# Group normalisation, softmax-gated mix of eight 3x3 convolutions, plus residual

A Trainium2 kernel in raw Bass, and a series of changes to it. Each change is traced through the code, then its result is given.

The kernel takes eight images two at a time, so a partition holds one channel of one image of the pair, and it runs four rounds of 18 tiles of 128 pixel pairs. The vector engine computes the group statistics, the set weights and the seeds in PSUM; the scalar and gpsimd engines build fp16 heads and tails of four transformed input points (for the first round the vector engine makes the tails and two of the points); the tensor engine multiplies them with the transformed kernels into three rotating PSUM bank pairs. The vector engine weights the eight sets and halves them, and gpsimd finishes the sum, adds bias and the input, and leaves the result to a DMA; in the last tile of the last round the vector engine finishes the sum itself. While round n runs, its tiles also carry the preparation of round n + 1. Every order between engines rests on counting semaphores such as `half_done`, `seeded`, `prep` and `t_done`, several of which are raised beforehand by memsets.

## The inputs

The reference program's inputs, by name, type and shape:

~~~text
x: float32 [8, 64, 48, 48]
L0_conv_coupler_w: float32 [8, 64, 1, 1]
L0_conv_coupler_b: float32 [8]
L0_conv_weight: float32 [64, 64, 8, 3, 3]
L0_conv_bias: float32 [64]
~~~

## The kernel

This version passes the check below.

~~~python
from contextlib import ExitStack
from concourse import mybir
F32 = mybir.dt.float32
F16 = mybir.dt.float16
I32 = mybir.dt.int32
ALU = mybir.AluOpType
ACT = mybir.ActivationFunctionType
AX = mybir.AxisListType
P = 128
IMAGES, C, H, W = 8, 64, 48, 48
SETS, K = 8, 3
HW = H * W
ROUNDS = IMAGES // 2
PW = W // 2
PAIRS = H * PW
TPI = PAIRS // P
TILES = 2 * TPI
PADDED = (H + 2) * PW
N = SETS * C
POINTS = (1, 2, 0, 3)
NP = len(POINTS)
CHUNK = 384
CHUNKS = HW // CHUNK
LOADS = 3
EPS = 1e-5
X_SCALE = 512.0
W_TOP = 2.0 ** 14
TINY = 2.0 ** -100
W_TAILS_OF_POINT = ((3, 3), (5, 5), (7, 8), (9, 10))
PIX = 2 * TILES
LOOK = 2
SETS_OF_BANKS = 3
WARM_SMALL = (28, 34)
WARM_WIDE = (15, 14)
W_STEPS = 8
PREP_CHAIN = 16
F_PARTS = 4
BIAS_TILES = 3
BIAS_PARTS = TPI // BIAS_TILES
TAIL_PARTS = 2
POINTS_AT = (5, 6, 8, 9)
HEADS_AT = (8, 9, 12, 13)
TAILS_TILE = (7, 8, 11, 12)
EDGES_AT = 10
LOAD_AT = 14
def program(nc, x, x_pix, weight, bias, coupler_w, coupler_b, matrices, out):
    with ExitStack() as ctx:
        def sb(name, shape, dt=F32):
            return ctx.enter_context(nc.sbuf_tensor(name, shape, dt))
        def sem(name):
            return ctx.enter_context(nc.semaphore(name))
        w_raw = sb("w_raw", [P, K, K, N])
        w_sum = sb("w_sum", [P, K, N])
        w_pts = sb("w_pts", [P, 2, K, N])
        w_head = sb("w_head", [P, NP, K, N], F16)
        w_tail = sb("w_tail", [P, NP, 2, N], F16)
        w_max_part = sb("w_max_part", [P, K])
        w_max = sb("w_max", [P, 2])
        tiny = sb("tiny", [P, 2])
        magnitude = sb("magnitude", [P, 2])
        inverse = sb("inverse", [P, 2])
        scale = sb("scale", [P, 2])
        half_scale = sb("half_scale", [P, 2])
        minus_half_scale = sb("minus_half_scale", [P, 2])
        undo = sb("undo", [P, 2])
        ones = sb("ones", [P, P])
        ones_exp = sb("ones_exp", [1, 1])
        cw_pair = sb("cw_pair", [P, 2, SETS])
        cw_pts = sb("cw_pts", [P, 2, 3, 2 * SETS], F16)
        cb_all = sb("cb_all", [P, SETS])
        bias_all = sb("bias_all", [P, C])
        mats = sb("mats", [P, 2, P])
        mean_mat, diff_mat = (mats[:, k, :] for k in range(2))
        minus_half = sb("minus_half", [P, 1])
        x_raw = sb("x_raw", [P, HW])
        stats = sb("stats", [P, CHUNKS, 6])
        mean_var = sb("mean_var", [P, 2])
        group = sb("group", [P, 3])
        mean = group[:, 0:1]
        twice_mean = sb("twice_mean", [P, 1])
        shift = sb("shift", [P, 1])
        diff_sq = sb("diff_sq", [P, 1])
        var_eps = sb("var_eps", [P, 1])
        rstd = sb("rstd", [P, 1])
        norm_scale = sb("norm_scale", [P, 1])
        v_pts = sb("v_pts", [P, NP, PAIRS])
        v_head = sb("v_head", [P, NP, PADDED], F16)
        v_tail = sb("v_tail", [P, NP, PADDED], F16)
        logit = sb("logit", [P, PIX, SETS])
        top = sb("top", [P, PIX])
        total = sb("total", [P, PIX])
        mix = sb("mix", [P, PIX, SETS])
        sel_next = sb("sel_next", [P, PIX * (SETS + 1)])
        sel_now = sb("sel_now", [P, PIX * (SETS + 1)])
        op = [sb(f"op{b}", [P, 2, NP, PADDED], F16) for b in range(2)]
        op_two = [sb(f"op_two{b}", [P, 2, PADDED], F16) for b in range(2)]
        m1_sb = sb("m1_sb", [P, LOOK, N])
        high = sb("high", [P, 2, SETS // 2, C])
        half = sb("half", [P, LOOK, 2, SETS // 2, C])
        quarter = sb("quarter", [P, 2, SETS // 4, C])
        mixed = sb("mixed", [P, 2, C])
        x_res = [sb(f"x_res{b}", [P, TPI, 2, C]) for b in range(2)]
        last_prod = sb("last_prod", [P, 2, SETS, C])
        last_quarter = sb("last_quarter", [P, 2, SETS // 4, C])
        last_mixed = sb("last_mixed", [P, 2, C])
        bias_part = sb("bias_part", [P, BIAS_TILES * 2, C])
        y_out = [sb(f"y_out{b}", [P, TPI, 2, C]) for b in range(2)]
        pair = [ctx.enter_context(nc.psum_tensor(f"pair{s}", [P, 2, N], F32)) for s in range(SETS_OF_BANKS)]
        side = ctx.enter_context(nc.psum_tensor("side", [P, N], F32))
        w_bank = ctx.enter_context(nc.psum_tensor("w_bank", [P, N], F32))
        logit_ps = side[:, 0:PIX * SETS]
        group_ps = side[:, PIX * SETS:PIX * SETS + 3]
        mats_loaded = sem("mats_loaded")
        small_loaded = sem("small_loaded")
        w_low = [sem(f"w_low{r}") for r in range(K)]
        w_high = [sem(f"w_high{r}") for r in range(K)]
        ready = sem("ready")
        cleared = sem("cleared")
        w_bounds = sem("w_bounds")
        w_chain = sem("w_chain")
        w_added = sem("w_added")
        w_sums = sem("w_sums")
        w_point1 = sem("w_point1")
        w_point2 = sem("w_point2")
        w_heads = [sem(f"w_heads{k}") for k in range(NP)]
        w_tails = sem("w_tails")
        w_minus = sem("w_minus")
        c_heads = sem("c_heads")
        c_tails = sem("c_tails")
        x_loaded = [sem(f"x_loaded{k}") for k in range(LOADS)]
        x_ahead = sem("x_ahead")
        prep = sem("prep")
        group_done = sem("group_done")
        rstd_done = sem("rstd_done")
        twice_done = sem("twice_done")
        bounds_set = sem("bounds_set")
        scale_ready = sem("scale_ready")
        v_done = sem("v_done")
        v_first = [sem(f"v_first{k}") for k in range(NP)]
        v_scaled = sem("v_scaled")
        edge_done = sem("edge_done")
        h_done = sem("h_done")
        t_done = sem("t_done")
        logit_done = sem("logit_done")
        exp_done = sem("exp_done")
        sel_done = sem("sel_done")
        sel_copied = sem("sel_copied")
        ops_in = [[sem(f"ops_in{b}_{g}") for g in range(2)] for b in range(2)]
        m1_done = sem("m1_done")
        m2_done = sem("m2_done")
        m1_copied = sem("m1_copied")
        seeded = sem("seeded")
        y_done = sem("y_done")
        low_done = sem("low_done")
        high_done = sem("high_done")
        half_done = sem("half_done")
        half_used = sem("half_used")
        mixed_done = sem("mixed_done")
        out_done = sem("out_done")
        xres_in = [sem(f"xres_in{b}") for b in range(2)]
        bias_done = sem("bias_done")
        xb_done = sem("xb_done")
        last_steps = [sem(f"last_steps{a}") for a in range(2)]
        stored = [sem(f"stored{b}") for b in range(2)]
        x_pair = x.rearrange("(n b) c h w -> n (b c) (h w)", b=2)
        x_pix_v = x_pix.rearrange("(n b) t p k -> n b p t k", b=2)
        out_v = out.rearrange("(n b) t p k -> n b p t k", b=2)
        sel_now_parts, sel_next_parts = ((sel[:, 0:PIX * SETS].rearrange("p (q s) -> p q s", s=SETS),
                                          sel[:, PIX * SETS:PIX * (SETS + 1)]) for sel in (sel_now, sel_next))
        sel_w, sel_sum = sel_now_parts
        def spread(ap, n):
            return ap.unsqueeze(2).to_broadcast([P, ap.shape[1], n])
        def point_operands(k, rows=slice(0, H)):
            even, odd = (x_raw[:, :].rearrange("p (h w a) -> p h w a", w=PW, a=2)[:, rows, :, a] for a in range(2))
            v_rows = v_pts[:, k, :].rearrange("p (h w) -> p h w", w=PW)[:, rows, :]
            return ((v_rows, even, odd),
                    (v_rows, odd, even),
                    (v_rows[:, :, 1:PW], odd[:, :, 0:PW - 1], odd[:, :, 1:PW]),
                    (v_rows[:, :, 0:PW - 1], even[:, :, 1:PW], even[:, :, 0:PW - 1]))[k]
        def x_part(m, k):
            cols = slice(k * (HW // LOADS), (k + 1) * (HW // LOADS))
            return x_raw[:, cols], x_pair[m, :, cols]
        block = ctx.enter_context(nc.Block())
        @block.sync
        def _(sp):
            def wait(signal, value):
                sp.wait_ge(signal, value)
                sp.nop(nofuse=True)
            def fill_ops(b, g, m):
                lo, pts = C * b, slice(2 * g, 2 * g + 2)
                heads = v_head[lo:lo + C, pts, :]
                wait(h_done, m * NP + 2 * g + 2)
                sp.dma_start(op[b][0:C, :, pts, :], heads.unsqueeze(1).to_broadcast([C, 2, 2, PADDED])) \
                    .then_inc(ops_in[b][g], 16)
                sp.dma_start(op[b][C:P, 1, pts, 0:PAIRS], heads[:, :, PW:PW + PAIRS]).then_inc(ops_in[b][g], 16)
                if g == 0:
                    sp.dma_start(op_two[b][C:P, :, :], v_head[lo:lo + C, 1, :].unsqueeze(1).to_broadcast([C, 2, PADDED])) \
                        .then_inc(ops_in[b][g], 16)
                else:
                    sp.dma_start(op_two[b][0:C, :, :], heads).then_inc(ops_in[b][g], 16)
                wait(t_done, m * NP + 2 * g + 2)
                sp.dma_start(op[b][C:P, 0, pts, :], v_tail[lo:lo + C, pts, :]).then_inc(ops_in[b][g], 16)
            def load_res(b, n):
                sp.dma_start(x_res[b].rearrange("p t a c -> p t (a c)"), x_pix_v[n, b, :, :, :]).then_inc(xres_in[b], 16)
            def last_store():
                sp.dma_start(out_v[ROUNDS - 1, 1, :, TPI - 1, :],
                             y_out[1][:, TPI - 1, :, :].rearrange("p a c -> p (a c)")).then_inc(stored[1], 16)
            def store(b, n, t0, t1):
                wait(out_done, n * TILES + b * TPI + t1 + 1)
                sp.dma_start(out_v[n, b, :, t0:t1, :],
                             y_out[b][:, t0:t1, :, :].rearrange("p t a c -> p t (a c)")).then_inc(stored[b], 16)
            for k in range(LOADS):
                sp.dma_start(*x_part(0, k)).then_inc(x_loaded[k], 16)
            sp.dma_start(mats[:, :, :], matrices).then_inc(mats_loaded, 16)
            for half_p, loaded in ((0, w_low), (1, w_high)):
                for r in range(K):
                    sp.dma_start(w_raw[C * half_p:C * half_p + C, r, :, :].rearrange("p b n -> p (b n)"),
                                 weight[:, r, :]).then_inc(loaded[r], 16)
            fill_ops(0, 0, 0)
            fill_ops(0, 1, 0)
            load_res(0, 0)
            def round_(n, more):
                wait(half_done, n * TILES + SETS_OF_BANKS)
                wait(out_done, n * TILES + 1)
                load_res(1, n)
                fill_ops(1, 0, n)
                fill_ops(1, 1, n)
                store(0, n, 0, TPI)
                if more:
                    load_res(0, n + 1)
                    wait(half_done, n * TILES + TPI + SETS_OF_BANKS)
                    fill_ops(0, 0, n + 1)
                    fill_ops(0, 1, n + 1)
                    store(1, n, 0, TPI)
                else:
                    store(1, n, 0, TPI - 2)
                    store(1, n, TPI - 2, TPI - 1)
                    for a in range(2):
                        wait(last_steps[a], 5)
                    last_store()
            with sp.Fori(0, ROUNDS - 1) as n:
                round_(n, True)
            round_(ROUNDS - 1, False)
            wait(stored[0], 16 * (ROUNDS + 1))
            wait(stored[1], 16 * (ROUNDS + 3))
        @block.tensor
        def _(pe):
            def group_sums(m):
                if not isinstance(m, int) or m:
                    pe.wait_ge(prep, m * PREP_CHAIN)
                pe.wait_ge(prep, m * PREP_CHAIN + 2)
                nc.tensor.matmul(group_ps[:, 0:2], mean_mat[:, :], mean_var[:, :], start=True, stop=True)
                nc.tensor.matmul(group_ps[:, 2:3], diff_mat[:, :], mean_var[:, 0:1], start=True, stop=True) \
                    .then_inc(group_done, 1)
            def logits(m):
                pe.wait_ge(t_done, m * NP + 2)
                lg = logit_ps.rearrange("p (b t a s) -> p t a b s", b=2, t=TPI, a=2)
                for t in range(TPI):
                    at = slice(PW + t * P, PW + (t + 1) * P)
                    parts = [(v, k, c) for k in range(2) for v, c in ((v_head, 0), (v_head, 1), (v_tail, 0))]
                    for n, (v, k, c) in enumerate(parts):
                        last = nc.tensor.matmul(lg[:, t, :, :, :], v[:, k, at], cw_pts[:, c, 1 - k:3 - k, :],
                                                start=n == 0, stop=n == len(parts) - 1)
                last.then_inc(logit_done, 1)
            def point(b, j, t, dst, fresh, first=False):
                at = t * P
                for r in range(K):
                    if first and (j == 0 or r == 0):
                        pe.wait_ge(w_heads[j], r + 1)
                    nc.tensor.matmul(dst, op[b][:, 0, j, at + r * PW:at + r * PW + P], w_head[:, j, r, :],
                                     start=fresh and r == 0, stop=False, skip_group_check=True)
                if first:
                    pe.wait_ge(w_tails, W_TAILS_OF_POINT[j][0])
                    if j == 3:
                        pe.wait_ge(w_minus, 1)
                after = slice(at + 2 * PW, at + 2 * PW + P)
                if j != 1:
                    nc.tensor.matmul(dst, op[b][:, 0, j, after] if j == 0 else op_two[b][:, j - 2, after], w_tail[:, j, 1, :],
                                     start=False, stop=False, skip_group_check=True)
                if first:
                    pe.wait_ge(w_tails, W_TAILS_OF_POINT[j][1])
                return nc.tensor.matmul(dst, op[b][:, 1, j, at:at + P], w_tail[:, j, 0, :],
                                        start=False, stop=True, skip_group_check=True)
            def first_point(i, a, n, first=False):
                b, t = i // TPI, i % TPI
                pe.wait_ge(half_done, n * TILES + i + 1)
                point(b, a, t, pair[i % SETS_OF_BANKS][:, a, :], True, first).then_inc((m1_done, m2_done)[a], 1)
            def first_points(i, n):
                if i % TPI == 0:
                    pe.wait_ge(ops_in[i // TPI][0], (n + 1) * 16 * F_PARTS)
                for a in range(2):
                    first_point(i, a, n)
            def last_points(i, n):
                b, t, s = i // TPI, i % TPI, i % SETS_OF_BANKS
                if t == 0:
                    pe.wait_ge(ops_in[b][1], (n + 1) * 16 * F_PARTS)
                for a in range(2):
                    pe.wait_ge(seeded, n * 2 * TILES + 2 * i + a + 1 + 2 * LOOK)
                    point(b, 2 + a, t, pair[s][:, a, :], False, i == 0).then_inc(y_done, 1)
            def round_(n, more):
                for i in range(TILES):
                    last_points(i, n)
                    if 0 < i < TILES - 2:
                        first_points(i + 2, n)
                    elif i >= TILES - 2 and more:
                        first_points(i + 2 - TILES, n + 1)
                    if more and i == 3:
                        group_sums(n + 1)
                    if more and i == 10:
                        logits(n + 1)
                if more:
                    first_points(2, n + 1)
            def warm_small(count):
                for k in range(count):
                    nc.tensor.matmul(w_bank[:, 2 * P:3 * P], ones[:, :], ones[:, :], start=True, stop=True)
            def warm_wide(count):
                for k in range(count):
                    nc.tensor.matmul(w_bank[:, :], v_head[:, 1, 0:P], v_head[:, 1, 0:N], start=True, stop=True)
            pe.wait_ge(ready, 1)
            warm_small(WARM_SMALL[0])
            pe.wait_ge(mats_loaded, 16)
            group_sums(0)
            warm_small(WARM_SMALL[1])
            pe.wait_ge(bounds_set, 2)
            pe.wait_ge(w_chain, 2)
            nc.tensor.matmul(w_bank[:, 0:2], ones[:, :], tiny[:, :], start=True, stop=False)
            nc.tensor.matmul(w_bank[:, 0:2], ones[:, :], w_max[:, :], start=False, stop=True).then_inc(w_added, 1)
            pe.wait_ge(h_done, 1)
            pe.wait_ge(w_chain, 3)
            warm_wide(WARM_WIDE[0])
            pe.wait_ge(c_tails, 1)
            logits(0)
            warm_wide(WARM_WIDE[1])
            pe.wait_ge(ops_in[0][0], 16 * F_PARTS)
            for a in range(2):
                for i in range(2):
                    first_point(i, a, 0, i == 0)
            first_points(2, 0)
            with pe.Fori(0, ROUNDS - 1) as n:
                round_(n, True)
            round_(ROUNDS - 1, False)
        @block.scalar
        def _(act):
            def edge(m, k):
                v_rows = v_pts[:, k, :].rearrange("p (h w) -> p h w", w=PW)
                x_rows = x_raw[:, :].rearrange("p (h w a) -> p h w a", w=PW, a=2)
                col, a = ((0, 1), (PW - 1, 0))[k - 2]
                act.activation(v_rows[:, :, col:col + 1], x_rows[:, :, col:col + 1, a], ACT.Identity,
                               bias=mean[:, 0:1], scale=-1.0).then_inc(edge_done, 1)
            def edges(m):
                act.wait_ge(scale_ready, m + 1)
                act.wait_ge(t_done, m * NP)
                for k in range(2, NP):
                    edge(m, k)
            def scaled_point(m, k):
                act.wait_ge(scale_ready, m + 1)
                act.wait_ge(v_done, (m - 1) * NP + k + 1)
                if k >= 2:
                    act.wait_ge(edge_done, m * 2 + k - 1)
                act.activation(v_pts[:, k, :], v_pts[:, k, :], ACT.Identity, bias=shift[:, 0:1] if k == 0 else 0.0,
                               scale=norm_scale[:, 0:1]).then_inc(v_scaled, 1)
            def input_heads(m, k):
                act.wait_ge(v_scaled, (m - 1) * NP + k + 1)
                for b in range(2):
                    act.wait_ge(ops_in[b][k // 2], m * 16 * F_PARTS)
                act.wait_ge(logit_done, m)
                act.activation(v_head[:, k, PW:PW + PAIRS], v_pts[:, k, :], ACT.Copy).then_inc(h_done, 1)
            def first_heads(k):
                act.wait_ge(scale_ready, 1)
                act.wait_ge(v_first[k], LOADS if k == 1 else 1)
                if k >= 2:
                    edge(0, k)
                    act.wait_ge(edge_done, k - 1)
                act.activation(v_head[:, k, PW:PW + PAIRS], v_pts[:, k, :], ACT.Copy, scale=norm_scale[:, 0:1]).then_inc(h_done, 1)
            def exponentials(m):
                act.wait_ge(prep, m * PREP_CHAIN + 9)
                act.activation(mix[:, :, :], logit[:, :, :], ACT.Exp).then_inc(exp_done, 1)
            def load_ahead(m):
                act.wait_ge(edge_done, m * 2)
                if isinstance(m, int) and m == 1:
                    for k in range(NP):
                        act.wait_ge(v_first[k], LOADS if k == 1 else 1)
                else:
                    act.wait_ge(v_done, (m - 1) * NP)
                act.dma_start(x_raw[:, :], x_pair[m, :, :]).then_inc(x_ahead, 16)
            def round_(n, more, ahead):
                for i in range(TILES):
                    act.wait_ge(m1_done, n * TILES + i + 1)
                    act.wait_ge(seeded, n * 2 * TILES + 2 * i + 2)
                    act.activation(m1_sb[:, i % LOOK, :], pair[i % SETS_OF_BANKS][:, 0, :], ACT.Copy) \
                        .then_inc(m1_copied, 1)
                    if more and i == EDGES_AT:
                        edges(n + 1)
                    if more and i in HEADS_AT:
                        scaled_point(n + 1, HEADS_AT.index(i))
                        input_heads(n + 1, HEADS_AT.index(i))
                    if ahead and i == LOAD_AT:
                        load_ahead(n + 2)
                    if more and i == 15:
                        exponentials(n + 1)
            def w_heads_of(k, rows=slice(0, K)):
                if k == 0:
                    act.wait_ge(w_point1, rows.stop)
                if k == 1:
                    act.wait_ge(w_point2, 1)
                src = w_pts[:, k, rows, :] if k < 2 else w_raw[:, rows, 2 * (k - 2), :]
                act.activation(w_head[:, k, rows, :], src, ACT.Copy,
                               scale=half_scale[:, 0:1] if k < 2 else scale[:, 0:1]).then_inc(w_heads[k], 1)
            def bound_of(r):
                act.wait_ge(w_low[r], 16)
                if r:
                    act.wait_ge(w_bounds, r)
                act.activation(w_pts[0:C, 1, :, :], w_raw[0:C, r, :, :], ACT.Abs, accum_out=w_max_part[0:C, r:r + 1]) \
                    .then_inc(w_bounds, 1)
            act.dma_start(bias_all[:, :], bias.partition_broadcast(P)).then_inc(small_loaded, 16)
            act.dma_start(cb_all[:, :], coupler_b.partition_broadcast(P)).then_inc(small_loaded, 16)
            act.wait_ge(cleared, 1)
            for b in range(2):
                act.dma_start(cw_pair[C * b:C * b + C, b, :], coupler_w).then_inc(small_loaded, 16)
            act.wait_ge(ready, 1)
            act.activation(ones_exp[:, :], ones[0:1, 0:1], ACT.Exp)
            bound_of(0)
            bound_of(1)
            first_heads(1)
            bound_of(2)
            first_heads(0)
            act.wait_ge(w_chain, W_STEPS)
            w_heads_of(0, slice(0, 1))
            first_heads(2)
            w_heads_of(0, slice(1, 2))
            first_heads(3)
            w_heads_of(0, slice(2, 3))
            w_heads_of(1)
            w_heads_of(2)
            act.wait_ge(w_tails, 6)
            act.activation(w_tail[C:P, 3, 1, :], w_tail[C:P, 2, 1, :], ACT.Copy, scale=-1.0).then_inc(w_minus, 1)
            w_heads_of(3)
            load_ahead(1)
            exponentials(0)
            with act.Fori(0, ROUNDS - 2) as n:
                round_(n, True, True)
            round_(ROUNDS - 2, True, False)
            round_(ROUNDS - 1, False, False)
        @block.vector
        def _(dve):
            def statistics(chunks):
                for k in chunks:
                    last = dve.bn_stats(stats[:, k, :], x_raw[:, k * CHUNK:(k + 1) * CHUNK])
                    if k == CHUNKS - 1:
                        last.then_inc(prep, 1)
            def aggregate(m):
                dve.wait_ge(prep, m * PREP_CHAIN + 1)
                dve.nop(nofuse=True)
                dve.bn_aggr(mean_var[:, :], stats[:, :, :]).then_inc(prep, 1)
            def group_variance(m):
                dve.wait_ge(group_done, m + 1)
                dve.wait_ge(edge_done, m * 2)
                dve.tensor_copy(group[:, :], group_ps).then_inc(prep, 1)
                dve.wait_ge(prep, m * PREP_CHAIN + 3)
                dve.tensor_tensor(diff_sq[:, :], group_ps[:, 2:3], group[:, 2:3], ALU.mult).then_inc(prep, 1)
                dve.wait_ge(prep, m * PREP_CHAIN + 4)
                dve.scalar_tensor_tensor(var_eps[:, :], group_ps[:, 1:2], EPS, diff_sq[:, :], ALU.add, ALU.add).then_inc(prep, 1)
            def scale_and_shift(m):
                dve.wait_ge(rstd_done, m + 1)
                dve.wait_ge(h_done, m * NP)
                dve.tensor_scalar(norm_scale[:, :], rstd[:, :], X_SCALE, None, ALU.mult).then_inc(prep, 1)
                dve.wait_ge(prep, m * PREP_CHAIN + 6)
                dve.scalar_tensor_tensor(shift[:, :], mean[:, :], -2.0, norm_scale[:, :], ALU.mult, ALU.mult) \
                    .then_inc(scale_ready, 1)
            def with_bias(m):
                dve.wait_ge(logit_done, m + 1)
                dve.scalar_tensor_tensor(logit[:, :, :], logit_ps.rearrange("p (q s) -> p q s", s=SETS), undo[:, 1:2],
                                         cb_all[:, :].unsqueeze(1).to_broadcast([P, PIX, SETS]), ALU.mult, ALU.add) \
                    .then_inc(prep, 1)
            def maximum(m):
                dve.wait_ge(prep, m * PREP_CHAIN + 7)
                dve.tensor_reduce(top[:, :], logit[:, :, :], axis=AX.X, op=ALU.max).then_inc(prep, 1)
            def less_maximum(m):
                dve.wait_ge(prep, m * PREP_CHAIN + 8)
                dve.tensor_tensor(logit[:, :, :], logit[:, :, :], spread(top[:, :], SETS), ALU.subtract).then_inc(prep, 1)
            def add_up(m):
                dve.wait_ge(exp_done, m + 1)
                dve.tensor_reduce(total[:, :], mix[:, :, :], axis=AX.X, op=ALU.add).then_inc(prep, 1)
            def invert(m):
                dve.wait_ge(prep, m * PREP_CHAIN + 10)
                dve.reciprocal(total[:, :], total[:, :]).then_inc(prep, 1)
            def divide(m):
                dve.wait_ge(prep, m * PREP_CHAIN + 11)
                dve.tensor_tensor(logit[:, :, :], mix[:, :, :], spread(total[:, :], SETS), ALU.mult).then_inc(prep, 1)
            def add_up_again(m):
                dve.wait_ge(prep, m * PREP_CHAIN + 12)
                dve.tensor_reduce(top[:, :], logit[:, :, :], axis=AX.X, op=ALU.add).then_inc(prep, 1)
            def invert_again(m):
                dve.wait_ge(prep, m * PREP_CHAIN + 13)
                dve.reciprocal(top[:, :], top[:, :]).then_inc(prep, 1)
            def divide_again(m):
                dve.wait_ge(prep, m * PREP_CHAIN + 14)
                dve.tensor_tensor(mix[:, :, :], logit[:, :, :], spread(top[:, :], SETS), ALU.mult).then_inc(prep, 1)
            def selection(m, dst, signal):
                dve.wait_ge(prep, m * PREP_CHAIN + 15)
                dve.tensor_reduce(dst[1], mix[:, :, :], axis=AX.X, op=ALU.add).then_inc(prep, 1)
                dve.tensor_scalar(dst[0], mix[:, :, :], undo[:, 0:1], None, ALU.mult).then_inc(signal, 1)
            def seed(i, n, pixels=(0, 1)):
                plus, minus = (pair[i % SETS_OF_BANKS][:, a, :] for a in range(2))
                m1 = m1_sb[:, i % LOOK, :]
                if 0 in pixels:
                    dve.wait_ge(m2_done, n * TILES + i + 1)
                    dve.wait_ge(m1_copied, n * TILES + i + 1)
                    dve.tensor_tensor(plus, minus, m1, ALU.add).then_inc(seeded, 1)
                if 1 in pixels:
                    dve.tensor_tensor(minus, m1, minus, ALU.subtract).then_inc(seeded, 1)
            def sets_of(i, lo):
                return pair[i % SETS_OF_BANKS][:, :, lo * C:(lo + SETS // 2) * C].rearrange("p a (s c) -> p a s c", c=C)
            def weights_of(i, lo):
                return sel_w[:, 2 * i:2 * i + 2, lo:lo + SETS // 2].unsqueeze(3).to_broadcast([P, 2, SETS // 2, C])
            def multiply(i, n):
                dve.wait_ge(half_done, n * TILES + i + SETS_OF_BANKS)
                dve.wait_ge(y_done, n * 2 * TILES + 2 * i + 2)
                dve.tensor_tensor(sets_of(i, 0), sets_of(i, 0), weights_of(i, 0), ALU.mult).then_inc(low_done, 1)
                dve.tensor_tensor(high[:, :, :, :], sets_of(i, SETS // 2), weights_of(i, SETS // 2), ALU.mult) \
                    .then_inc(high_done, 1)
            def halve(i, n):
                dve.wait_ge(half_used, n * TILES + i + 1)
                dve.wait_ge(low_done, n * TILES + i + 1)
                dve.wait_ge(high_done, n * TILES + i + 1)
                dve.tensor_tensor(half[:, i % LOOK, :, :, :].rearrange("p a s c -> p a (s c)"),
                                  pair[i % SETS_OF_BANKS][:, :, 0:N // 2],
                                  high[:, :, :, :].rearrange("p a s c -> p a (s c)"), ALU.add).then_inc(half_done, 1)
            def last_tile(n):
                i = TILES - 1
                b, t = i // TPI, i % TPI
                hf = half[:, i % LOOK, :, :, :]
                dve.wait_ge(half_used, n * TILES + i + 1)
                dve.wait_ge(xb_done, (n * 2 + b + 1) * BIAS_PARTS)
                dve.wait_ge(stored[b], n * 16 + 16)
                def product(a):
                    dve.wait_ge(y_done, n * 2 * TILES + 2 * i + a + 1)
                    dve.tensor_tensor(last_prod[:, a, :, :],
                                      pair[i % SETS_OF_BANKS][:, a, :].rearrange("p (s c) -> p s c", c=C),
                                      spread(sel_w[:, 2 * i + a, :], C), ALU.mult).then_inc(last_steps[a], 1)
                def to_four(a):
                    dve.wait_ge(last_steps[a], 1)
                    dve.tensor_tensor(hf[:, a, :, :], last_prod[:, a, 0:SETS // 2, :],
                                      last_prod[:, a, SETS // 2:SETS, :], ALU.add).then_inc(last_steps[a], 1)
                def to_two(a):
                    dve.wait_ge(last_steps[a], 2)
                    dve.tensor_tensor(last_quarter[:, a, :, :], hf[:, a, 0:2, :], hf[:, a, 2:4, :], ALU.add) \
                        .then_inc(last_steps[a], 1)
                def to_one(a):
                    dve.wait_ge(last_steps[a], 3)
                    dve.tensor_tensor(last_mixed[:, a, :], last_quarter[:, a, 0, :], last_quarter[:, a, 1, :], ALU.add) \
                        .then_inc(last_steps[a], 1)
                def result(a):
                    dve.wait_ge(last_steps[a], 4)
                    dve.tensor_tensor(y_out[b][:, t, a, :], last_mixed[:, a, :], x_res[b][:, t, a, :], ALU.add) \
                        .then_inc(last_steps[a], 1)
                product(0)
                to_four(0)
                product(1)
                to_two(0)
                to_four(1)
                to_one(0)
                to_two(1)
                result(0)
                to_one(1)
                result(1)
            def take_selection(n):
                dve.wait_ge(sel_done, n)
                dve.wait_ge(half_done, n * TILES + SETS_OF_BANKS)
                dve.wait_ge(bias_done, n * 2 * BIAS_PARTS)
                dve.tensor_copy(sel_now[:, :], sel_next[:, :]).then_inc(sel_copied, 1)
            def round_(n, more):
                for i in range(TILES):
                    if i == 0:
                        dve.wait_ge(sel_copied, n + 1)
                    if i + 1 < TILES or more:
                        multiply(i, n)
                        halve(i, n)
                    else:
                        last_tile(n)
                    if more and i == 0:
                        dve.wait_ge(x_ahead, (n + 1) * 16)
                        statistics(range(CHUNKS // 2))
                    if more and i == 1:
                        statistics(range(CHUNKS // 2, CHUNKS))
                    if more and i == 2:
                        aggregate(n + 1)
                    if more and i == 4:
                        group_variance(n + 1)
                    if more and i == 5:
                        scale_and_shift(n + 1)
                    if more and i == 11:
                        with_bias(n + 1)
                        maximum(n + 1)
                    if more and i == 12:
                        less_maximum(n + 1)
                    if more and i == 13:
                        add_up(n + 1)
                    if more and i == 14:
                        invert(n + 1)
                        divide(n + 1)
                    if more and i == 15:
                        add_up_again(n + 1)
                        invert_again(n + 1)
                    if more and i == 16:
                        divide_again(n + 1)
                        selection(n + 1, sel_next_parts, sel_done)
                    if i + 2 < TILES:
                        seed(i + 2, n)
                    elif more:
                        seed(i + 2 - TILES, n + 1)
                if more:
                    take_selection(n + 1)
            dve.memset(diff_sq[:, :], 0.0).then_inc(seeded, 2 * LOOK)
            dve.memset(var_eps[:, :], 0.0).then_inc(half_done, SETS_OF_BANKS)
            def first_point_tails():
                for r, lo, hi, slot in ((0, 0, C, 0), (1, C, P, 0), (2, 0, P, 1)):
                    dve.wait_ge(w_heads[0], r + 1)
                    dve.scalar_tensor_tensor(w_tail[lo:hi, 0, slot, :], w_pts[lo:hi, 0, r, :], half_scale[lo:hi, 0:1],
                                             w_head[lo:hi, 0, r, :], ALU.mult, ALU.subtract).then_inc(w_tails, 1)
            def second_point_tails():
                dve.wait_ge(w_heads[1], 1)
                for r, lo, hi, k, slot in ((0, 0, C, 1, 0), (1, C, P, 1, 0), (2, C, P, 2, 1)):
                    dve.scalar_tensor_tensor(w_tail[lo:hi, k, slot, :], w_pts[lo:hi, 1, r, :], half_scale[lo:hi, 0:1],
                                             w_head[lo:hi, 1, r, :], ALU.mult, ALU.subtract).then_inc(w_tails, 1)
            def last_point_tails(k, part):
                dve.wait_ge(w_heads[k], 1)
                src = w_raw[:, :, 2 * (k - 2), :]
                if part == 0:
                    dve.scalar_tensor_tensor(w_tail[0:C, k, :, :], src[0:C, 0:K:2, :], scale[0:C, 0:1],
                                             w_head[0:C, k, 0:K:2, :], ALU.mult, ALU.subtract).then_inc(w_tails, 1)
                else:
                    dve.scalar_tensor_tensor(w_tail[C:P, k, 0, :], src[C:P, 1, :], scale[C:P, 0:1],
                                             w_head[C:P, k, 1, :], ALU.mult, ALU.subtract).then_inc(w_tails, 1)
            def coupler_parts():
                cw = cw_pair[:, :, :].rearrange("p b s -> p (b s)")
                cw_two = cw.unsqueeze(1).to_broadcast([P, 2, 2 * SETS])
                dve.wait_ge(w_chain, W_STEPS)
                dve.tensor_scalar(cw_pts[:, 0, 1:3, :], cw_two, half_scale[:, 1:2], None, ALU.mult)
                dve.tensor_scalar(cw_pts[:, 0, 0, :], cw, minus_half_scale[:, 1:2], None, ALU.mult).then_inc(c_heads, 1)
                dve.wait_ge(c_heads, 1)
                dve.scalar_tensor_tensor(cw_pts[:, 1, 1:3, :], cw_two, half_scale[:, 1:2], cw_pts[:, 0, 1:3, :],
                                         ALU.mult, ALU.subtract)
                dve.scalar_tensor_tensor(cw_pts[:, 1, 0, :], cw, minus_half_scale[:, 1:2], cw_pts[:, 0, 0, :],
                                         ALU.mult, ALU.subtract).then_inc(c_tails, 1)
            def first_input_point():
                v_out, even, odd = point_operands(0)
                dve.wait_ge(twice_done, 1)
                dve.scalar_tensor_tensor(v_out, even, twice_mean[:, 0:1], odd, ALU.subtract, ALU.add).then_inc(v_first[0], 1)
            def fourth_input_point():
                v_out, left, right = point_operands(3)
                dve.tensor_tensor(v_out, left, right, ALU.subtract).then_inc(v_first[3], 1)
            def input_tails_of(k, nth):
                dve.wait_ge(h_done, nth)
                dve.scalar_tensor_tensor(v_tail[:, k, PW:PW + PAIRS], v_pts[:, k, :], norm_scale[:, 0:1],
                                         v_head[:, k, PW:PW + PAIRS], ALU.mult, ALU.subtract).then_inc(t_done, 1)
            def kernel_sum(r):
                dve.wait_ge(w_high[r], 16)
                dve.wait_ge(w_low[r], 16)
                dve.tensor_tensor(w_sum[:, r, :], w_raw[:, r, 0, :], w_raw[:, r, 2, :], ALU.add).then_inc(w_sums, 1)
            def kernel_point1(r):
                dve.wait_ge(w_sums, r + 1)
                dve.tensor_tensor(w_pts[:, 0, r, :], w_sum[:, r, :], w_raw[:, r, 1, :], ALU.add).then_inc(w_point1, 1)
            def kernel_point2():
                dve.wait_ge(w_sums, K)
                dve.wait_ge(w_bounds, K)
                dve.tensor_tensor(w_pts[:, 1, :, :], w_sum[:, :, :], w_raw[:, :, 1, :], ALU.subtract).then_inc(w_point2, 1)
            def weight_bound():
                dve.wait_ge(w_bounds, K)
                dve.tensor_reduce(w_max[0:C, 0:1], w_max_part[0:C, :], axis=AX.X, op=ALU.max).then_inc(w_chain, 1)
            def scales():
                dve.wait_ge(w_added, 1)
                dve.tensor_scalar(magnitude[:, :].bitcast(I32), w_bank[:, 0:2].bitcast(I32), 0x7F800000, None,
                                  ALU.bitwise_and).then_inc(w_chain, 1)
                dve.wait_ge(w_chain, 3)
                dve.reciprocal(inverse[:, :], magnitude[:, :]).then_inc(w_chain, 1)
                dve.tensor_scalar(undo[:, :], magnitude[:, :], 1.0 / (W_TOP * X_SCALE), None, ALU.mult).then_inc(w_chain, 1)
                dve.wait_ge(w_chain, 4)
                for dst, by in ((half_scale, W_TOP / 2), (minus_half_scale, -W_TOP / 2), (scale, W_TOP)):
                    dve.tensor_scalar(dst[:, :], inverse[:, :], by, None, ALU.mult).then_inc(w_chain, 1)
            dve.memset(tiny[:, :], TINY).then_inc(bounds_set, 1)
            dve.memset(w_max[C:P, 0:1], 0.0).then_inc(bounds_set, 1)
            for j in range(LOADS):
                dve.wait_ge(x_loaded[j], 16)
                statistics(range(j * CHUNKS // LOADS, (j + 1) * CHUNKS // LOADS))
            aggregate(0)
            dve.wait_ge(small_loaded, 16 * 4)
            dve.tensor_reduce(w_max[:, 1:2], cw_pair[:, :, :].rearrange("p b s -> p (b s)"), axis=AX.X, op=ALU.max,
                              apply_absolute_value=True).then_inc(w_chain, 1)
            group_variance(0)
            dve.tensor_scalar(twice_mean[:, :], group_ps[:, 0:1], 2.0, None, ALU.mult).then_inc(twice_done, 1)
            scale_and_shift(0)
            first_input_point()
            fourth_input_point()
            input_tails_of(1, 1)
            weight_bound()
            kernel_sum(0)
            kernel_point1(0)
            scales()
            input_tails_of(0, 2)
            coupler_parts()
            kernel_sum(1)
            kernel_point1(1)
            input_tails_of(2, 3)
            kernel_sum(2)
            kernel_point1(2)
            kernel_point2()
            first_point_tails()
            input_tails_of(3, 4)
            second_point_tails()
            with_bias(0)
            maximum(0)
            less_maximum(0)
            last_point_tails(2, 0)
            last_point_tails(2, 1)
            seed(0, 0)
            add_up(0)
            last_point_tails(3, 0)
            invert(0)
            last_point_tails(3, 1)
            divide(0)
            seed(1, 0, (0,))
            add_up_again(0)
            seed(1, 0, (1,))
            invert_again(0)
            divide_again(0)
            selection(0, sel_now_parts, sel_copied)
            with dve.Fori(0, ROUNDS - 1) as n:
                round_(n, True)
            round_(ROUNDS - 1, False)
        @block.gpsimd
        def _(pool):
            def inverse_deviation(m):
                pool.wait_ge(prep, m * PREP_CHAIN + 5)
                pool.tensor_tensor(rstd[:, :], var_eps[:, :], minus_half[:, :], ALU.pow).then_inc(rstd_done, 1)
            def input_tails(m, k):
                pool.wait_ge(h_done, m * NP + k + 1)
                for b in range(2):
                    pool.wait_ge(ops_in[b][k // 2], m * 16 * F_PARTS)
                pool.wait_ge(logit_done, m)
                for part in range(TAIL_PARTS):
                    lo, hi = part * (PAIRS // TAIL_PARTS), (part + 1) * (PAIRS // TAIL_PARTS)
                    last = pool.tensor_tensor(v_tail[:, k, PW + lo:PW + hi], v_pts[:, k, lo:hi],
                                              v_head[:, k, PW + lo:PW + hi], ALU.subtract)
                last.then_inc(t_done, 1)
            def input_point(m, k):
                pool.wait_ge(x_ahead, m * 16)
                pool.wait_ge(t_done, m * NP - NP + 2 * (k // 2) + 2)
                v_out, left, right = point_operands(k)
                pool.tensor_tensor(v_out, left, right, ALU.add if k == 0 else ALU.subtract).then_inc(v_done, 1)
            def raw_point(k, j):
                rows = slice(j * (H // LOADS), (j + 1) * (H // LOADS))
                v_out, left, right = point_operands(k, rows)
                pool.tensor_tensor(v_out, left, right, ALU.subtract).then_inc(v_first[k], 1)
            def input_and_bias(b, j, n):
                pool.wait_ge(sel_copied, n + 1)
                done = (n * 2 + b) * BIAS_PARTS + j
                t0, t1 = j * BIAS_TILES, (j + 1) * BIAS_TILES
                q0, q1 = 2 * (b * TPI + t0), 2 * (b * TPI + t1)
                pool.wait_ge(xb_done, done)
                pool.tensor_tensor(bias_part[:, :, :], bias_all[:, :].unsqueeze(1).to_broadcast([P, q1 - q0, C]),
                                   spread(sel_sum[:, q0:q1], C), ALU.mult).then_inc(bias_done, 1)
                pool.wait_ge(xres_in[b], (n + 1) * 16)
                pool.wait_ge(bias_done, done + 1)
                xr = x_res[b][:, t0:t1, :, :].rearrange("p t a c -> p (t a) c")
                pool.tensor_tensor(xr, xr, bias_part[:, :, :], ALU.add).then_inc(xb_done, 1)
            def finish(i, n):
                b, t = i // TPI, i % TPI
                pool.wait_ge(half_done, n * TILES + i + 1 + SETS_OF_BANKS)
                hf = half[:, i % LOOK, :, :, :]
                pool.tensor_tensor(quarter[:, :, :, :].rearrange("p a s c -> p a (s c)"),
                                   hf[:, :, 0:2, :].rearrange("p a s c -> p a (s c)"),
                                   hf[:, :, 2:4, :].rearrange("p a s c -> p a (s c)"), ALU.add).then_inc(half_used, 1)
                pool.wait_ge(half_used, n * TILES + i + 1 + LOOK)
                pool.tensor_tensor(mixed[:, :, :], quarter[:, :, 0, :], quarter[:, :, 1, :], ALU.add).then_inc(mixed_done, 1)
                pool.wait_ge(mixed_done, n * TILES + i + 1)
                if t % BIAS_TILES == 0:
                    pool.wait_ge(xb_done, (n * 2 + b) * BIAS_PARTS + t // BIAS_TILES + 1)
                if t == 0:
                    pool.wait_ge(stored[b], n * 16 + 16)
                pool.tensor_tensor(y_out[b][:, t, :, :], mixed[:, :, :], x_res[b][:, t, :, :], ALU.add).then_inc(out_done, 1)
            def round_(n, more):
                input_and_bias(0, 0, n)
                for i in range(TILES):
                    if i + 1 < TILES or more:
                        finish(i, n)
                    if more and i == 4:
                        inverse_deviation(n + 1)
                    if i + 1 < 2 * BIAS_PARTS:
                        input_and_bias((i + 1) // BIAS_PARTS, (i + 1) % BIAS_PARTS, n)
                    if more and i in POINTS_AT:
                        input_point(n + 1, POINTS_AT.index(i))
                    if more and i in TAILS_TILE:
                        input_tails(n + 1, TAILS_TILE.index(i))
            pool.memset(cw_pair[:, :, :], 0.0).then_inc(cleared, 1)
            pool.memset(minus_half[:, :], -0.5)
            pool.memset(ones[:, :], 1.0)
            for edge in (0, PW + PAIRS):
                pool.memset(v_head[:, :, edge:edge + PW], 0.0)
                last = pool.memset(v_tail[:, :, edge:edge + PW], 0.0)
            last.then_inc(ready, 1)
            pool.wait_ge(ready, 1)
            pool.memset(quarter[:, 0, 0, 0:1], 0.0).then_inc(half_used, LOOK)
            pool.memset(mixed[:, 0, 0:1], 0.0).then_inc(out_done, 1)
            for b in range(2):
                pool.memset(y_out[b][:, 0, 0, 0:1], 0.0).then_inc(stored[b], 16)
            for j in range(LOADS):
                pool.wait_ge(x_loaded[j], 16)
                raw_point(1, j)
            inverse_deviation(0)
            v_out, left, right = point_operands(2)
            pool.tensor_tensor(v_out, left, right, ALU.subtract).then_inc(v_first[2], 1)
            pool.wait_ge(small_loaded, 16 * 4)
            with pool.Fori(0, ROUNDS - 1) as n:
                round_(n, True)
            round_(ROUNDS - 1, False)
def kernel(x, L0_conv_coupler_w, L0_conv_coupler_b, L0_conv_weight, L0_conv_bias):
    import numpy as np
    import concourse.bacc as bacc
    from concourse.bass_utils import run_bass_kernel_spmd
    x = np.asarray(x)
    x_pix = x.transpose(0, 2, 3, 1).reshape(IMAGES, TPI, P, 2 * C)
    weight = np.asarray(L0_conv_weight).transpose(1, 3, 4, 2, 0).reshape(C, K, K * N)
    same_group = np.kron(np.eye(P // 2, dtype=np.float32), np.ones((2, 2), np.float32))
    eye = np.eye(P, dtype=np.float32)
    matrices = np.stack([0.5 * same_group, eye - 0.5 * same_group], axis=1)
    host = {
        "x": x,
        "x_pix": x_pix,
        "weight": weight,
        "bias": np.asarray(L0_conv_bias),
        "coupler_w": np.asarray(L0_conv_coupler_w).reshape(SETS, C).T,
        "coupler_b": np.asarray(L0_conv_coupler_b),
        "matrices": matrices,
    }
    host = {name: np.ascontiguousarray(a) for name, a in host.items()}
    nc = bacc.Bacc("TRN2", target_bir_lowering=False, num_devices=1)
    args = {name: nc.dram_tensor(name, a.shape, F32, kind="ExternalInput").ap() for name, a in host.items()}
    out = nc.dram_tensor("out", x_pix.shape, F32, kind="ExternalOutput").ap()
    program(nc, out=out, **args)
    got = run_bass_kernel_spmd(nc, [host], core_ids=[0]).results[0]["out"]
    return got.reshape(IMAGES, H, W, C).transpose(0, 3, 1, 2)
~~~

## The check

Each version is built for the chip and then run in the instruction-level simulator with its race detector on. The run must end, and the outputs must be finite and agree with the reference within bounds. A version can fail by a data race (a PSUM bank conflict among them), a semaphore race, a deadlock, NaN or inf, wrong values, a read of memory that it has not written, or a refusal by the build. The simulator fills memory that was never written with NaN and refuses most reads of bytes that still belong to an earlier tile.

## Change 1, to the kernel above

~~~diff
--- before.py
+++ after.py
@@ -30,8 +30,7 @@
 PIX = 2 * TILES
 LOOK = 2
 SETS_OF_BANKS = 3
-WARM_SMALL = (28, 34)
-WARM_WIDE = (15, 14)
+WARM = 8
 W_STEPS = 8
 PREP_CHAIN = 16
 F_PARTS = 4
@@ -306,31 +305,22 @@
                         first_points(i + 2 - TILES, n + 1)
                     if more and i == 3:
                         group_sums(n + 1)
-                    if more and i == 10:
+                    if more and i == 11:
                         logits(n + 1)
                 if more:
                     first_points(2, n + 1)
-            def warm_small(count):
-                for k in range(count):
-                    nc.tensor.matmul(w_bank[:, 2 * P:3 * P], ones[:, :], ones[:, :], start=True, stop=True)
-            def warm_wide(count):
-                for k in range(count):
-                    nc.tensor.matmul(w_bank[:, :], v_head[:, 1, 0:P], v_head[:, 1, 0:N], start=True, stop=True)
-            pe.wait_ge(ready, 1)
-            warm_small(WARM_SMALL[0])
             pe.wait_ge(mats_loaded, 16)
             group_sums(0)
-            warm_small(WARM_SMALL[1])
-            pe.wait_ge(bounds_set, 2)
+            pe.wait_ge(ready, 1)
             pe.wait_ge(w_chain, 2)
             nc.tensor.matmul(w_bank[:, 0:2], ones[:, :], tiny[:, :], start=True, stop=False)
             nc.tensor.matmul(w_bank[:, 0:2], ones[:, :], w_max[:, :], start=False, stop=True).then_inc(w_added, 1)
             pe.wait_ge(h_done, 1)
             pe.wait_ge(w_chain, 3)
-            warm_wide(WARM_WIDE[0])
+            for k in range(WARM):
+                nc.tensor.matmul(w_bank[:, :], v_head[:, 1, 0:P], v_head[:, 1, 0:N], start=True, stop=True)
             pe.wait_ge(c_tails, 1)
             logits(0)
-            warm_wide(WARM_WIDE[1])
             pe.wait_ge(ops_in[0][0], 16 * F_PARTS)
             for a in range(2):
                 for i in range(2):
@@ -589,21 +579,19 @@
                         group_variance(n + 1)
                     if more and i == 5:
                         scale_and_shift(n + 1)
-                    if more and i == 11:
+                    if more and i == 12:
                         with_bias(n + 1)
                         maximum(n + 1)
-                    if more and i == 12:
                         less_maximum(n + 1)
-                    if more and i == 13:
+                    if more and i == 14:
                         add_up(n + 1)
-                    if more and i == 14:
                         invert(n + 1)
                         divide(n + 1)
                     if more and i == 15:
                         add_up_again(n + 1)
                         invert_again(n + 1)
+                        divide_again(n + 1)
                     if more and i == 16:
-                        divide_again(n + 1)
                         selection(n + 1, sel_next_parts, sel_done)
                     if i + 2 < TILES:
                         seed(i + 2, n)
~~~

The change removes the warm-up matmuls except eight, drops the `bounds_set` wait before the `w_bank` matmuls, and moves `logits` and several softmax steps to other tiles. Two things are to be checked: whether `w_chain` at 2 orders the memsets of `tiny` and `w_max[C:P, 0:1]` before those matmuls, and whether `logit_done` and `exp_done` can be raised without anything behind the vector waits on them.

Both memsets stand before the first `bn_stats`. `w_max[C:P, 0:1]` starts at partition 64 and `stats` at partition 0; the Trainium skill's page "VectorE: DVE Perf Modes" says that an instruction whose output starts in another quadrant than the last output starts only when every earlier Vector instruction has finished. `w_chain` is raised by the reduce into `w_max[:, 1:2]` and then by `weight_bound`, both behind that `bn_stats` in a strict FIFO. At 2, `tiny` and `w_max` are written; `ready` still covers `ones`.

`with_bias` now follows `halve(12)`. Tensor tile 11 needs `seed(11)` from vector tile 9, `half_done` at `n * 18 + 14`, which is 3 + 11 and so `halve(10)`, and for `logits` a `t_done` from gpsimd tile 8, which needs `halve(8)`.

`add_up` now follows `halve(14)`. `exponentials` at scalar tile 15 needs `less_maximum` from vector tile 12, `seed(13)` from tile 11, and `first_points(15)`, which needs `halve(12)`. Nothing behind either vector wait is needed to meet it.

Verdict: it passes the check.

Result: the version passed the check.

## Change 2, to the kernel above

~~~diff
--- before.py
+++ after.py
@@ -125,6 +125,8 @@
         w_heads = [sem(f"w_heads{k}") for k in range(NP)]
         w_tails = sem("w_tails")
         w_minus = sem("w_minus")
+        w_scaled = sem("w_scaled")
+        w_fourth = sem("w_fourth")
         c_heads = sem("c_heads")
         c_tails = sem("c_tails")
         x_loaded = [sem(f"x_loaded{k}") for k in range(LOADS)]
@@ -270,15 +272,20 @@
                     nc.tensor.matmul(dst, op[b][:, 0, j, at + r * PW:at + r * PW + P], w_head[:, j, r, :],
                                      start=fresh and r == 0, stop=False, skip_group_check=True)
                 if first:
-                    pe.wait_ge(w_tails, W_TAILS_OF_POINT[j][0])
-                    if j == 3:
+                    if j < 3:
+                        pe.wait_ge(w_tails, W_TAILS_OF_POINT[j][0])
+                    else:
+                        pe.wait_ge(w_fourth, 1)
                         pe.wait_ge(w_minus, 1)
                 after = slice(at + 2 * PW, at + 2 * PW + P)
                 if j != 1:
                     nc.tensor.matmul(dst, op[b][:, 0, j, after] if j == 0 else op_two[b][:, j - 2, after], w_tail[:, j, 1, :],
                                      start=False, stop=False, skip_group_check=True)
                 if first:
-                    pe.wait_ge(w_tails, W_TAILS_OF_POINT[j][1])
+                    if j < 3:
+                        pe.wait_ge(w_tails, W_TAILS_OF_POINT[j][1])
+                    else:
+                        pe.wait_ge(w_fourth, 2)
                 return nc.tensor.matmul(dst, op[b][:, 1, j, at:at + P], w_tail[:, j, 0, :],
                                         start=False, stop=True, skip_group_check=True)
             def first_point(i, a, n, first=False):
@@ -434,7 +441,9 @@
             w_heads_of(2)
             act.wait_ge(w_tails, 6)
             act.activation(w_tail[C:P, 3, 1, :], w_tail[C:P, 2, 1, :], ACT.Copy, scale=-1.0).then_inc(w_minus, 1)
-            w_heads_of(3)
+            act.activation(w_raw[:, :, 2, :], w_raw[:, :, 2, :], ACT.Copy, scale=scale[:, 0:1]).then_inc(w_scaled, 1)
+            act.wait_ge(w_scaled, 1)
+            act.activation(w_head[:, 3, :, :], w_raw[:, :, 2, :], ACT.Copy).then_inc(w_heads[3], 1)
             load_ahead(1)
             exponentials(0)
             with act.Fori(0, ROUNDS - 2) as n:
@@ -715,9 +724,7 @@
             last_point_tails(2, 1)
             seed(0, 0)
             add_up(0)
-            last_point_tails(3, 0)
             invert(0)
-            last_point_tails(3, 1)
             divide(0)
             seed(1, 0, (0,))
             add_up_again(0)
@@ -810,6 +817,14 @@
             inverse_deviation(0)
             v_out, left, right = point_operands(2)
             pool.tensor_tensor(v_out, left, right, ALU.subtract).then_inc(v_first[2], 1)
+            pool.wait_ge(w_heads[3], 1)
+            src = w_raw[:, :, 2, :]
+            for half_p, (lo, hi, rows, slots) in enumerate(((0, C, slice(0, K, 2), slice(0, 2)), (C, P, slice(1, 2), slice(0, 1)))):
+                if half_p:
+                    pool.wait_ge(w_fourth, 1)
+                pool.tensor_tensor(w_tail[lo:hi, 3, slots, :], src[lo:hi, rows, :], w_head[lo:hi, 3, rows, :],
+                                   ALU.subtract).then_inc(w_fourth, 1)
+            pool.wait_ge(w_fourth, 2)
             pool.wait_ge(small_loaded, 16 * 4)
             with pool.Fori(0, ROUNDS - 1) as n:
                 round_(n, True)
~~~

The change scales `w_raw[:, :, 2, :]` in place on the scalar engine and computes the fourth point's tails on gpsimd under `w_fourth`. Two things are to be checked: whether every read of unscaled `w_raw[:, :, 2, :]` finishes before that overwrite, and whether `w_fourth`, `w_minus` and the remaining `w_tails` counts cover each `w_tail` slice before `point` reads it.

`w_raw[:, :, 2, :]` is read unscaled by `bound_of` on the scalar engine and by `kernel_sum` on the vector engine. `kernel_point1` and `kernel_point2` read column 1, and `last_point_tails(2, ...)` reads column 0. Before the overwrite the scalar engine passes `act.wait_ge(w_chain, W_STEPS)`; one of those 8 steps is `weight_bound`, which waits for `w_bounds` at 3, so the three bounds are finished. `w_heads_of(1)` waits for `w_point2`, and `kernel_point2` for `w_sums` at 3, so the three sums are finished. The head is then made from the scaled column after `w_scaled`, and gpsimd reads after `w_heads[3]`.

For `j == 3`, slot 1 is read after `w_fourth` at 1, which covers partitions 0 to 63, and `w_minus`, which covers 64 to 127. Slot 0 is read after `w_fourth` at 2, which adds its upper half. The vector engine raises `w_tails` 3 + 3 + 2 = 8 times, and the largest count still awaited is the 8 of `j == 2`. Every slice is written before its matmul and every wait has its increments.

Verdict: it passes the check.

Result: the version passed the check.

## Change 3, to the kernel above

~~~diff
--- before.py
+++ after.py
@@ -589,14 +589,12 @@
                         group_variance(n + 1)
                     if more and i == 5:
                         scale_and_shift(n + 1)
-                    if more and i == 11:
+                    if more and i == 12:
                         with_bias(n + 1)
                         maximum(n + 1)
-                    if more and i == 12:
                         less_maximum(n + 1)
-                    if more and i == 13:
+                    if more and i == 14:
                         add_up(n + 1)
-                    if more and i == 14:
                         invert(n + 1)
                         divide(n + 1)
                     if more and i == 15:
~~~

The change moves `with_bias` and `maximum` from tile 11 to 12 and `add_up` from tile 13 to 14 on the vector engine. Two things are to be checked: whether `exponentials` can raise `exp_done` without needing vector work placed after `add_up`, and whether the steps still raise `prep` in the order that the `PREP_CHAIN` offsets count.

`add_up` now stands in vector tile 14, after `halve(14)` and in front of `seed(16)`. `exponentials` follows the scalar engine's copy of tile 15. That copy waits for `seeded` at `n * 36 + 32`, which is 4 from the memset plus 28 from `seed(0)` to `seed(13)`, and `seed(13)` is in vector tile 11. It also waits for `first_points(15)` in tensor tile 13, which needs `half_done` at `n * 18 + 16`, 3 + 13, so `halve(12)`; `last_points(13)` ahead of it needs `seed(13)`. The wait for `prep` at offset 9 is met by `less_maximum` in vector tile 12. All of this lies ahead of `add_up`, so `exp_done` comes without `seed(16)`.

`with_bias`, `maximum` and `less_maximum` raise `prep` to offsets 7, 8 and 9 in tile 12. `add_up`, `invert` and `divide` raise 10, 11 and 12 in tile 14; tile 15 raises 13 and 14, tile 16 raises 15 and 16. The sequence on the one vector queue is unchanged, so each wait still names its own predecessor. `logit_ps` stays intact meanwhile, since `group_sums` of the next round waits for all 16.

Verdict: it passes the check.

Result: the version passed the check.

## Change 4, on top of change 1

~~~diff
--- before.py
+++ after.py
@@ -312,6 +312,7 @@
             pe.wait_ge(mats_loaded, 16)
             group_sums(0)
             pe.wait_ge(ready, 1)
+            pe.wait_ge(bounds_set, 2)
             pe.wait_ge(w_chain, 2)
             nc.tensor.matmul(w_bank[:, 0:2], ones[:, :], tiny[:, :], start=True, stop=False)
             nc.tensor.matmul(w_bank[:, 0:2], ones[:, :], w_max[:, :], start=False, stop=True).then_inc(w_added, 1)
@@ -666,8 +667,8 @@
                 dve.wait_ge(w_chain, 4)
                 for dst, by in ((half_scale, W_TOP / 2), (minus_half_scale, -W_TOP / 2), (scale, W_TOP)):
                     dve.tensor_scalar(dst[:, :], inverse[:, :], by, None, ALU.mult).then_inc(w_chain, 1)
-            dve.memset(tiny[:, :], TINY).then_inc(bounds_set, 1)
-            dve.memset(w_max[C:P, 0:1], 0.0).then_inc(bounds_set, 1)
+            dve.memset(tiny[:, :], TINY)
+            dve.memset(w_max[C:P, 0:1], 0.0).then_inc(cleared, 1)
             for j in range(LOADS):
                 dve.wait_ge(x_loaded[j], 16)
                 statistics(range(j * CHUNKS // LOADS, (j + 1) * CHUNKS // LOADS))
~~~

The change adds a tensor-engine wait for `bounds_set` at 2 and makes the vector memsets of `tiny` and `w_max` raise `cleared` once instead of `bounds_set`. Two things are to be checked: whether `bounds_set` is still raised to 2 by some instruction, and whether `cleared` at 1 tells the scalar engine that the gpsimd memset of `cw_pair` is done before its DMAs.

`bounds_set` was raised by the two vector memsets, once each. The first now raises nothing and the second raises `cleared`, and no other line raises `bounds_set`. The tensor engine's `pe.wait_ge(bounds_set, 2)` therefore has 0 of its 2 increments and can never pass. This stop is reached only after `mats_loaded`, `group_sums(0)` and `ready`, and a standstill shows only once every other queue has stopped too.

`cleared` is met earlier. Gpsimd raises it by 1 with its first instruction, the memset of `cw_pair`. The vector engine now also raises it by 1, with the last of four memsets that have no wait in front of them. Nothing orders those two engines here, so either may bring `cleared` to 1. The scalar engine starts two DMAs and comes to `act.wait_ge(cleared, 1)`, which either increment satisfies. If the vector memset comes first, the `coupler_w` DMAs into `cw_pair` may run while gpsimd is still to zero it, and the zeros can erase loaded weights. The wait at 1 no longer names its producer: a semaphore race, and one that a chip can suffer.

Verdict: it fails with a semaphore race.

Result: the version failed with a semaphore race.

~~~text
SemaphoreRace: Activation (I-1349) waits for semaphore $109 cleared >= 1, which can be met by Pool (I-2511) (incremented it to 1) and also by DVE (I-1767) (incremented it to 2): on hardware the wait may pass after either.
~~~

## Change 5, on top of change 1

~~~diff
--- before.py
+++ after.py
@@ -312,6 +312,7 @@
             pe.wait_ge(mats_loaded, 16)
             group_sums(0)
             pe.wait_ge(ready, 1)
+            pe.wait_ge(bounds_set, 2)
             pe.wait_ge(w_chain, 2)
             nc.tensor.matmul(w_bank[:, 0:2], ones[:, :], tiny[:, :], start=True, stop=False)
             nc.tensor.matmul(w_bank[:, 0:2], ones[:, :], w_max[:, :], start=False, stop=True).then_inc(w_added, 1)
@@ -579,12 +580,14 @@
                         group_variance(n + 1)
                     if more and i == 5:
                         scale_and_shift(n + 1)
-                    if more and i == 12:
+                    if more and i == 11:
                         with_bias(n + 1)
                         maximum(n + 1)
+                    if more and i == 12:
                         less_maximum(n + 1)
+                    if more and i == 13:
+                        add_up(n + 1)
                     if more and i == 14:
-                        add_up(n + 1)
                         invert(n + 1)
                         divide(n + 1)
                     if more and i == 15:
~~~

The change adds a `bounds_set` wait before the `w_bank` matmuls and spreads `with_bias` through `add_up` over tiles 11, 12 and 13, with `logits` left at tile 11. Two things are to be checked: whether `logits` at tile 11 can finish without vector work that follows `with_bias`, and whether `exp_done` can be raised without vector work that follows `add_up` at tile 13.

`with_bias` stands in vector tile 11 after `halve(11)`, in front of `seed(13)`. On the tensor engine `logits` follows `last_points(11)` and `first_points(13)`. The former waits for `seeded` at `n * 36 + 28`, which is 4 + 24, so `seed(11)` from vector tile 9. The latter waits for `half_done` at `n * 18 + 14`, which is 3 + 11, so `halve(10)`. `logits` waits for the second tail of the round, raised in gpsimd tile 8 after `halve(8)` and after the scalar engine's head in its tile 9, which needs `seed(7)` and `first_points(9)`. None of it lies behind `with_bias`.

`add_up` stands in tile 13 after `halve(13)`, in front of `seed(15)`. The scalar copy of tile 15 needs `seeded` at `n * 36 + 32`, so `seed(13)` from tile 11, and `first_points(15)`, which needs `halve(12)`. `exponentials` then needs `prep` at offset 9, raised by `less_maximum` in tile 12. `exp_done` therefore needs only vector work ahead of `add_up`. The new `bounds_set` wait is met by two vector memsets with no wait in front of them.

Verdict: it passes the check.

Result: the version passed the check.

## Change 6, on top of change 1

~~~diff
--- before.py
+++ after.py
@@ -305,13 +305,14 @@
                         first_points(i + 2 - TILES, n + 1)
                     if more and i == 3:
                         group_sums(n + 1)
-                    if more and i == 11:
+                    if more and i == 10:
                         logits(n + 1)
                 if more:
                     first_points(2, n + 1)
             pe.wait_ge(mats_loaded, 16)
             group_sums(0)
             pe.wait_ge(ready, 1)
+            pe.wait_ge(bounds_set, 2)
             pe.wait_ge(w_chain, 2)
             nc.tensor.matmul(w_bank[:, 0:2], ones[:, :], tiny[:, :], start=True, stop=False)
             nc.tensor.matmul(w_bank[:, 0:2], ones[:, :], w_max[:, :], start=False, stop=True).then_inc(w_added, 1)
~~~

The change moves `logits(n + 1)` from tile 11 back to tile 10 and adds a tensor-engine wait for `bounds_set` at 2 before the `w_bank` matmuls. Two things are to be checked: whether `bounds_set` reaches 2 with no dependence on those matmuls, and whether the `t_done` wait in `logits` at tile 10 can be met without later tensor-engine work.

The vector memsets of `tiny` and `w_max[C:P, 0:1]` each carry `.then_inc(bounds_set, 1)`, 1 + 1 = 2. In front of them the vector queue holds only the memsets of `diff_sq` and `var_eps`, and no wait. They need nothing from the tensor engine, so `pe.wait_ge(bounds_set, 2)` is met whatever the `w_bank` matmuls do.

At tile 10 `logits` waits for `t_done` at `(n + 1) * 4 + 2`, raised by `input_tails` for point 1 in gpsimd tile 8. Ahead of it, `finish(8)` waits for `half_done` at `n * 18 + 12`, which is 3 + 9, so `halve(8)`, and `multiply(8)` needs `y_done` from `last_points(8)`. The head comes from scalar tile 9, whose copy waits for `m1_done` at `n * 18 + 10`, raised by `first_points(9)` in tensor tile 7. The scale behind that head needs `group_sums` from tensor tile 3. All the tensor work named is in tiles 3, 7 and 8, ahead of `logits`. Within a round the vector engine asks for `logit_done` only in tile 12, after `halve(12)`, so it is not holding back any of this either.

Verdict: it passes the check.

Result: the version passed the check.
